# A change to a kernel

A Trainium2 kernel in raw Bass. Each change is traced through the code before it is run; then its result is given, and at the end why.

## The inputs

From the reference program:

~~~python
kernel_name = 'mk_gnn_ffn_d4_gnn_r16_22e692'
~~~

The reference program's inputs, by name, type and shape:

~~~text
x: float32 [3125, 256]
src: int32 [50000]
dst: int32 [50000]
edge_attr_256: float32 [50000, 256]
L0_gnn_W: float32 [256, 8, 32]
L0_gnn_att_src: float32 [8, 32]
L0_gnn_att_dst: float32 [8, 32]
L0_gnn_bias: float32 [256]
L0_ffn_gate_w: float32 [256, 16]
L0_ffn_gate_b: float32 [16]
L0_ffn_w1: float32 [16, 256, 512]
L0_ffn_b1: float32 [16, 512]
L0_ffn_w2: float32 [16, 512, 256]
L0_ffn_b2: float32 [16, 256]
L0_ffn_gamma: float32 [256]
L0_ffn_beta: float32 [256]
L1_gnn_W: float32 [8, 256, 32]
L1_gnn_a_src: float32 [8, 32]
L1_gnn_a_dst: float32 [8, 32]
L1_ffn_Wr: float32 [256, 8]
L1_ffn_br: float32 [8]
L1_ffn_W1: float32 [8, 256, 512]
L1_ffn_b1: float32 [8, 512]
L1_ffn_W2: float32 [8, 512, 256]
L1_ffn_b2: float32 [8, 256]
L1_ffn_gamma: float32 [256]
L1_ffn_beta: float32 [256]
L2_gnn_W1: float32 [256, 8, 32]
L2_gnn_a_src1: float32 [8, 32]
L2_gnn_a_dst1: float32 [8, 32]
L2_gnn_b1: float32 [256]
L2_gnn_W2: float32 [256, 1, 256]
L2_gnn_a_src2: float32 [1, 256]
L2_gnn_a_dst2: float32 [1, 256]
L2_gnn_b2: float32 [256]
L2_ffn_W_gat: float32 [256, 16]
L2_ffn_att_src: float32 [4, 4]
L2_ffn_att_dst: float32 [4, 4]
L2_ffn_b_gat: float32 [16]
L2_ffn_ln_gamma: float32 [16]
L2_ffn_ln_beta: float32 [16]
L2_ffn_W1: float32 [4, 256, 512]
L2_ffn_b1: float32 [4, 512]
L2_ffn_W2: float32 [4, 512, 256]
L2_ffn_b2: float32 [4, 256]
L2_ffn_edge_index: int32 [2, 65536]
L3_gnn_Wq: float32 [256, 256]
L3_gnn_bq: float32 [256]
L3_gnn_Wk: float32 [256, 256]
L3_gnn_bk: float32 [256]
L3_gnn_Wv: float32 [256, 256]
L3_gnn_bv: float32 [256]
L3_gnn_We: float32 [256, 256]
L3_gnn_Ws: float32 [256, 256]
L3_gnn_bs: float32 [256]
L3_ffn_Wr: float32 [256, 8]
L3_ffn_br: float32 [8]
L3_ffn_W1: float32 [8, 256, 256]
L3_ffn_b1: float32 [8, 256]
L3_ffn_g1: float32 [8, 256]
L3_ffn_be1: float32 [8, 256]
L3_ffn_m1: float32 [8, 256]
L3_ffn_v1: float32 [8, 256]
L3_ffn_W2: float32 [8, 256, 256]
L3_ffn_b2: float32 [8, 256]
L3_ffn_g2: float32 [8, 256]
L3_ffn_be2: float32 [8, 256]
L3_ffn_m2: float32 [8, 256]
L3_ffn_v2: float32 [8, 256]
L3_ffn_Wo: float32 [8, 256, 256]
L3_ffn_bo: float32 [8, 256]
~~~

## The kernel

This version passes the check below. Parts that the changes do not touch are left out, as marked.

~~~python
import math
from contextlib import ExitStack
import numpy as np
import concourse.bass as bass
from concourse import mybir
F32 = mybir.dt.float32
BF16 = mybir.dt.bfloat16
I32 = mybir.dt.int32
U32 = mybir.dt.uint32
ALU = mybir.AluOpType
ACT = mybir.ActivationFunctionType
AX = mybir.AxisListType
# ... lines 13 to 25 left out
SLOTS = 4
# ... lines 27 to 29 left out
NB = STEPS // BATCH
# ... lines 31 to 40 left out
CK = 16
NCK = STEPS // CK
GR = 4
# ... lines 44 to 51 left out
assert STEPS % (2 * CK) == 0 and CK * HEADS == P and CK == 4 * GR
# ... lines 53 to 64 left out
    def sem(self, name):
        return self.stack.enter_context(self.nc.semaphore(f"{self.name}_{name}"))
class Chain:
    def __init__(self, eng, sem):
        self.eng, self.sem, self.n = eng, sem, 0
# ... lines 70 to 120 left out
def edge_schedule(nc, K, src, dst, unused_rows):
# ... lines 122 to 125 left out
    with Phase(nc, "sched") as ph:
# ... lines 127 to 184 left out
        with nc.Block() as block:
            @block.gpsimd
            def _(pool):
# ... lines 188 to 195 left out
                for g in range(G4):
                    for a in range(2):
                        for n in range(2):
                            nc.gpsimd.indirect_dma_start(
                                out=lines_i[:, g, a, n, :], out_offset=None, in_=pad_d[a],
                                in_offset=bass.IndirectOffsetOnAxis(ap=line[:, g, n:n + 1], axis=0)).then_inc(rows_in, 16)
# ... lines 202 to 238 left out
            def _(act):
# ... lines 240 to 244 left out
                whole, over = divmod((STEPS * P - N_EDGES) * D // P, wide)
# ... lines 246 to 250 left out
            def _(dve):
# ... lines 252 to 320 left out
                ch.note(nc.vector.memset(K.src_t[:, STEPS:TAB], 0))
# ... lines 322 to 328 left out
                for n, to in enumerate((K.rel_t, K.bad_t, K.src_t, K.id_t, K.last_t)):
# ... lines 330 to 359 left out
def norm_stats(nc, dve, ch, y, ph, stats_done, var_ready, std_ready, eps, stat, mean, rstd, a, b):
    with dve.Fori(0, NT // UN) as i:
        for u in range(UN):
            nc.vector.bn_stats(stat[:, bass.ds(i * UN + u, 1), :].rearrange("p a s -> p (a s)"),
                               y[:, bass.ds(i * UN + u, 1), :].rearrange("p a s -> p (a s)")).then_inc(stats_done, 1)
# ... lines 365 to 380 left out
def norm_and_transpose(nc, K, name, y, xn, xnT, norm=True):
    with Phase(nc, name) as ph:
# ... lines 383 to 387 left out
        with nc.Block() as block:
            if norm:
                @block.vector
                def _(dve):
                    ch = Chain(dve, dv)
                    norm_stats(nc, dve, ch, y, ph, stats_done, var_ready, std_ready, 1e-5, stat, mean, rstd, a, b)
                    with dve.Fori(0, NT // UN) as i:
                        for u in range(UN):
                            t = i * UN + u
                            nc.vector.tensor_scalar(xn[:, bass.ds(t, 1), :].rearrange("p a s -> p (a s)"),
                                                    y[:, bass.ds(t, 1), :].rearrange("p a s -> p (a s)"),
                                                    mean[:, bass.ds(t, 1)], rstd[:, bass.ds(t, 1)],
# ... lines 400 to 411 left out
            def _(act):
# ... lines 413 to 415 left out
                with act.Fori(0, NT // UN) as i:
                    for u in range(UN):
                        act.wait_ge(turned, i * UN + u + 1)
                        nc.scalar.copy(xnT[:, :, bass.ds((i * UN + u) * P, P)], ps[u][:]).then_inc(kept, 1)
class TileNorm:
# ... lines 421 to 433 left out
    def rows(self, dve, g):
        ts = self.groups[g]
        at = slice(ts[0], ts[-1] + 1)
        dve.wait_ge(self.stats_done, ts[-1] + 1)
        row_scales(self.nc, dve, self.chain, self.var_ready, self.std_ready, self.eps, self.stat[:, at, :],
                   self.mean[:, at], self.rstd[:, at], self.a[:, at], self.b[:, at], g + 1)
# ... lines 440 to 442 left out
    def root(self, act, g):
        at = slice(self.groups[g][0], self.groups[g][-1] + 1)
        act.wait_ge(self.var_ready, g + 1)
        self.nc.scalar.activation(self.b[:, at], self.a[:, at], ACT.Sqrt).then_inc(self.std_ready, 1)
# ... lines 447 to 457 left out
class Kept:
    def __init__(self, nc, stack):
# ... lines 460 to 471 left out
        self.src_t = sb("src_t", [P, TAB], U32)
# ... lines 473 to 486 left out
def norm_project(nc, K, name, y, xn, xnT, norm, w_view, att, att_heads, h_rows, adp, own):
    with Phase(nc, name) as ph:
# ... lines 489 to 498 left out
        with nc.Block() as block:
# ... lines 500 to 503 left out
            def _(sp):
# ... lines 505 to 513 left out
                with sp.Fori(0, NT // UN) as i:
                    sp.wait_ge(h_kept, i * UN + UN)
                    sp.dma_start(h_rows[bass.ds(i * UN * P, UN * P), :].rearrange("(t p) d -> p t d", p=P),
                                 h[:, bass.ds(i * UN, UN), 0:RW]).then_inc(stored, 16)
# ... lines 518 to 521 left out
                if norm:
                    nt.stats(dve, 0)
                ch.note(nc.vector.memset(adp[:, NT], 0.0))
                if norm:
                    nt.rows(dve, 0)
                dve.wait_ge(w_in, 16 * w_loads(w_view))
                for a in range(2):
                    for c in range(DC):
                        ch.note(nc.vector.tensor_tensor(prod[:, a, c, :], w[:, c, 0:D], a_b[:, a, :], ALU.mult))
                ch.settle()
                for a in range(2):
                    ch.note(nc.vector.tensor_reduce(red[:, a], prod[:, a].rearrange("p c (h f) -> p c h f", h=att_heads), AX.X, ALU.add))
                ch.settle()
                for a in range(2):
                    to = w[:, :, D + a * HEADS:D + (a + 1) * HEADS]
                    frm = red[:, a] if att_heads == HEADS else red[:, a].to_broadcast([P, DC, HEADS])
                    nc.vector.tensor_copy(to, frm).then_inc(w_ready, 1)
                if norm:
                    nt.stats(dve, 1)
                    nt.rows(dve, 1)
                dve.wait_ge(h_kept, NT)
                near = h[:, :, RW:RW + HEADS]
                left = near
                for j in range(PIECES):
                    piece = adp[:, 0:NT, j, :]
                    ch.link(nc.vector.tensor_copy(piece, left))
                    if j + 1 < PIECES:
                        ch.link(nc.vector.tensor_tensor(rest[:], left, piece, ALU.subtract))
                        left = rest[:]
                if own is not None:
                    ch.link(nc.vector.tensor_tensor(own[:], h[:, :, HW:RW], near, ALU.add))
                    nc.vector.scalar_tensor_tensor(own[:], own[:], 0.2, own[:], ALU.mult, ALU.max)
            @block.tensor
            def _(pe):
                for t in range(AHEAD):
                    nt.turn(pe, t, norm)
                pe.wait_ge(w_ready, 2)
                for t in range(NT):
                    if t + AHEAD < NT:
                        nt.turn(pe, t + AHEAD, norm)
                    pe.wait_ge(nt.kept, t + 1)
                    if t >= UN:
                        pe.wait_ge(h_kept, t + 1 - UN)
                    for c in range(DC):
                        last = nc.tensor.matmul(ps[t % UN][:], xnT[:, c, t * P:(t + 1) * P], w[:, c, :], start=(c == 0), stop=(c == DC - 1))
                    last.then_inc(projected, 1)
            @block.scalar
            def _(act):
                if norm:
                    nt.root(act, 0)
                for t in range(AHEAD):
                    nt.keep(act, t)
                for t in range(NT):
                    if t + AHEAD < NT:
                        if norm and t + AHEAD == HEAD_TILES:
                            nt.root(act, 1)
                        nt.keep(act, t + AHEAD)
                    act.wait_ge(projected, t + 1)
                    nc.scalar.copy(h[:, t, 0:HW].rearrange("p (h c) -> p h c", c=HC)[:, :, 0:C], ps[t % UN][:, 0:D].rearrange("p (h c) -> p h c", c=C))
                    nc.scalar.copy(h[:, t, HW:RW + HEADS], ps[t % UN][:, D:D + 2 * HEADS]).then_inc(h_kept, 1)
def w_loads(w_view):
    return sum(len(w_view(c)) for c in range(DC)) + 2
class EdgeTerms:
    PER_CHUNK = 4
    WALKS = 4
    TILES = -(-N_EDGES // P)
    def __init__(self, walk, edge_attr, we, rows):
        own = self.PER_CHUNK * (NCK - 2)
        self.attr, self.we, self.rows = edge_attr, we, rows
        head = 2 if walk < self.WALKS - 1 else 1
        assert (self.WALKS - 1) * (2 + own) + own + 1 == self.TILES
        base = walk * (2 + own)
        self.first = base + (2 if head == 2 else 0)
        start = base if head == 2 else self.TILES - 1
        self.head = (start * P, min((start + head) * P, N_EDGES))
    def edges(self, c):
        start = (self.first + c * self.PER_CHUNK) * P
        return slice(start, start + self.PER_CHUNK * P)
def gat_edges(nc, K, name, h_rows, adp, acc, loops, part):
    MW = HW + (HEADS if loops else 0)
    NG4 = CK // GR
    SUM0 = 16
    SL, PER = 3, 6
    assert (NCK - 2) % PER == 0 and PER % SL == 0 and PER % 2 == 0
    with Phase(nc, name) as ph:
        stage = ph.sb("stage", [P, SL, CK, RW])
        rel_b = ph.sb("rel_b", [P, 2, CK * P], BF16)
        hotT = ph.sb("hotT", [P, CK * P], BF16)
        hot = ph.sb("hot", [P, NG4, GR, P])
        msg = ph.sb("msg", [P, 2, GR, MW])
        z = ph.sb("z", [P, CK, HEADS])
        lg = ph.sb("lg", [P, 2, CK, HEADS])
        ad = ph.sb("ad", [P, CK, HEADS])
        last_max = ph.sb("last_max", [P, 2, CK, HEADS]) if loops else None
        local = ph.sb("local", [P, 2, P])
        placed = ph.sb("placed", [P, CK, 2])
        run = ph.sb("run", [HEADS, 2 * CK])
        top = ph.sb("top", [HEADS, 2, 2 * CK])
        top_c = ph.sb("top_c", [HEADS, 1])
        f = ph.sb("f", [HEADS, 1])
        f_diag = ph.sb("f_diag", [HEADS, HEADS])
        first_hot = ph.sb("first_hot", [HEADS, P])
        spread = ph.sb("spread", [HEADS, 2, CK, HEADS])
        init = ph.sb("init", [P, 2])
        fwd = ph.sb("fwd", [P, P])
        seg_max = ph.sb("seg_max", [P, P])
        x = ph.sb("x", [P, CK, HEADS])
        ps_sum = [ph.psum(f"ps_sum{u}", [P, MW]) for u in range(GR)]
        ps_ad = ph.psum("ps_ad", [P, CK, PIECES, HEADS])
        ps_p = ph.psum("ps_p", [P, CK, HEADS])
        ps_w = ph.psum("ps_w", [P, 2 * P + 2 * CK + 2 + HEADS])
        ps_e = ph.psum("ps_e", [P, 2 * D])
        we = ph.sb("we", [P, DC, D])
        ea = ph.sb("ea", [P, 2, EdgeTerms.PER_CHUNK, D])
        eaT = ph.sb("eaT", [P, 2, DC, P])
        e_s = ph.sb("e_s", [P, 2, EdgeTerms.PER_CHUNK, D])
        head_rows = part.head[1] - part.head[0]
        head_tiles = [P] * (head_rows // P) + ([head_rows % P] if head_rows % P else [])
        NTERM = NCK - 2
        we_in, ea_turned, eaT_kept, e_made, e_kept = (ph.sem(s) for s in ("we_in", "ea_turned", "eaT_kept", "e_made", "e_kept"))
        ea_in = [ph.sem(f"ea_in{m}") for m in range(2)]
        e_stored = [ph.sem(f"e_stored{m}") for m in range(2)]
# ... lines 644 to 650 stand in the diff
                                "f_made", "diag_made", "f_placed", "inits_made", "maxed", "max_turned", "x_made", "p_made", "scaled",
                                "hot_near", "hot_built", "msg_built", "w_placed", "summed", "added", "dv"))
        with nc.Block() as block:
            @block.gpsimd
# ... lines 655 to 660 stand in the diff
                                pool.wait_ge(lg_turned, c - SL + 2)
                            elif g == 2:
                                pool.wait_ge(ends_placed, c - SL + 2)
                            elif g == 3:
# ... lines 665 to 671 stand in the diff
                    if len(head_tiles) > 1:
                        return buf[:, 1, 0:len(head_tiles), :], rows.rearrange("(u p) d -> p u d", p=P)
                    return buf[0:head_tiles[0], 1, 0, :], rows
                def store(c):
                    sp.wait_ge(e_kept, 2 * c + 3)
                    if c < 0:
                        frm, to = head_view(e_s, part.rows[part.head[0]:part.head[1], :])
                    else:
                        frm, to = e_s[:, c % 2], part.rows[part.edges(c), :].rearrange("(u p) d -> p u d", p=P)
                    sp.dma_start(to, frm).then_inc(e_stored[c % 2], 16)
                for c in range(NCK):
                    if c >= 2:
                        sp.wait_ge(hotT_built, c - 1)
                    sp.dma_start(rel_b[:, c % 2, :], over_partitions(K.rel_rows[c * CK:(c + 1) * CK, :].rearrange("s e -> (s e)"))).then_inc(rel_in[c % 2], 16)
                    if c == 0:
                        sp.dma_start(we[:], part.we.rearrange("(c p) f -> p c f", p=P)).then_inc(we_in, 16)
                        to, frm = head_view(ea, part.attr[part.head[0]:part.head[1], :])
                        sp.dma_start(to, frm).then_inc(ea_in[1], 16)
                    if c < NTERM:
                        if c >= 1:
                            sp.wait_ge(ea_turned, 2 * c - 1)
                        sp.dma_start(ea[:, c % 2], part.attr[part.edges(c), :].rearrange("(u p) d -> p u d", p=P)).then_inc(ea_in[c % 2], 16)
                    if 1 <= c < 2:
                        store(-1)
                    if 3 <= c < NTERM + 3:
                        store(c - 3)
                for c in range(NCK - 3, NTERM):
                    store(c)
                for m in range(2):
                    sp.wait_ge(e_stored[m], 16 * (NTERM // 2 + 1))
            @block.vector
            def _(dve):
                SEG2 = 2
                STEP = SEG2 + 2 + 2 + 2
                def nodes_hot(c, j, i):
                    m = i % 2
                    dve.wait_ge(rel_in[m], j * (PER // 2 * 16) + (i // 2 * 16 + 16))
                    if not (isinstance(c, int) and c == 0):
                        dve.wait_ge(expanded, c)
                    nc.vector.tensor_scalar(hotT[:], rel_b[:, m, :], K.row[:], None, ALU.is_equal).then_inc(hotT_built, 1)
                def logits(c, j, i):
# ... lines 713 to 719 stand in the diff
                    nc.vector.scalar_tensor_tensor(lg[:, m], z[:], 0.2, z[:], ALU.mult, ALU.max).then_inc(lg_made, 1)
                def tile_ends(c, i, add):
                    cut_f, cut_r = (cut[:, bass.ds(c, 1), :].rearrange("p c e -> p (c e)") for cut in (K.cuts_f, K.cuts_r))
                    dve.wait_ge(lg_turned, c + 1)
                    nc.vector.tensor_tensor_scan(local[:, 1, :], cut_f, lgT, NEG, ALU.add, ALU.max).then_inc(dv, 1)
                    add(0)
                    nc.vector.tensor_tensor_scan(local[:, 0, :][:, ::-1], cut_r, lgT[:, ::-1], NEG, ALU.add, ALU.max).then_inc(dv, 1)
                    add(1)
                    dve.wait_ge(dv, c * STEP + SEG2 + 2)
                    cols = local[:].rearrange("p a e -> p (a e)")[:, 0:2 * P:2 * P - 1]
                    nc.vector.tensor_tensor(placed[:], cols.unsqueeze(1).to_broadcast([P, CK, 2]), bcast(K.of_tile[:], 2), ALU.mult).then_inc(ends_made, 1)
                    add(2)
                    add(3)
                def tile_tops(c, i, add):
                    m = i % 2
                    link_f, link_r = (link[:, bass.ds(c, 1), :].rearrange("p c e -> p (c e)") for link in (K.links_f, K.links_r))
                    before = top[:, 1 - m, 2 * CK - 1:2 * CK]
                    dve.wait_ge(ends_placed, c + 1)
                    nc.vector.tensor_tensor_scan(run[:], link_f, ps_ends, before, ALU.add, ALU.max).then_inc(dv, 1)
                    dve.wait_ge(dv, c * STEP + SEG2 + 3)
                    nc.vector.tensor_tensor_scan(top[:, m, :][:, ::-1], link_r, run[:][:, ::-1], NEG, ALU.add, ALU.max).then_inc(dv, 1)
                    add(0)
                    dve.wait_ge(dv, c * STEP + SEG2 + 4)
                    nc.vector.scalar_tensor_tensor(top_c[:], top[:, m, 0:1], link_f[:, 0:1], before, ALU.add, ALU.max).then_inc(topc_made, 1)
                    by_end = top[:, m, :].rearrange("h (k j) -> h j k", j=2)
                    nc.vector.tensor_tensor(spread[:], bcast(by_end, HEADS), K.head_of[:].unsqueeze(1).to_broadcast([HEADS, 2, CK, HEADS]),
                                            ALU.mult).then_inc(tops_spread, 1)
                    for u in range(1, GR):
                        add(u)
                def edge_maxima(c, i, add):
                    cut_f, cut_r = (cut[:, bass.ds(c, 1), :].rearrange("p c e -> p (c e)") for cut in (K.cuts_f, K.cuts_r))
                    nc.vector.tensor_scalar(first_hot[:], K.col[0:HEADS, :], K.first_rel[:, bass.ds(c, 1)], None, ALU.is_equal)
                    dve.wait_ge(inits_made, c + 1)
                    nc.vector.tensor_copy(init[:], ps_init).then_inc(dv, 1)
                    add(0)
                    dve.wait_ge(dv, c * STEP + SEG2 + 5)
                    nc.vector.tensor_tensor_scan(fwd[:], cut_f, lgT, init[:, 0:1], ALU.add, ALU.max).then_inc(dv, 1)
                    add(1)
                    dve.wait_ge(f_made, c + 1)
                    nc.vector.scalar_tensor_tensor(f_diag[:], K.ident[0:HEADS, 0:HEADS], f[:], K.ident[0:HEADS, 0:HEADS], ALU.mult, ALU.subtract).then_inc(diag_made, 1)
                    dve.wait_ge(dv, c * STEP + SEG2 + 6)
                    nc.vector.tensor_tensor_scan(seg_max[:][:, ::-1], cut_r, fwd[:][:, ::-1], init[:, 1:2], ALU.add, ALU.max).then_inc(maxed, 1)
                    add(2)
                    add(3)
                def exponents(c, i):
                    m = i % 2
                    dve.wait_ge(max_turned, c + 1)
                    by_edge = maxT.rearrange("p (k h) -> p k h", h=HEADS)
                    if loops:
                        nc.vector.tensor_tensor(last_max[:, m], by_edge, bcast(K.last_t[:, bass.ds(c * CK, CK)], HEADS), ALU.mult)
                    nc.vector.tensor_tensor(x[:], lg[:, m], by_edge, ALU.subtract).then_inc(x_made, 1)
                def weigh(c, i, g):
                    if g == 0:
                        dve.wait_ge(p_made, c + 1)
                    dve.wait_ge(summed, c * CK + (GR * g + SUM0 - GR))
                    nc.vector.tensor_tensor(msg[:, g % 2, :, 0:HW].rearrange("p u (h c) -> p u h c", c=HC),
                                            stage[:, i % SL, g * GR:(g + 1) * GR, 0:HW].rearrange("p u (h c) -> p u h c", c=HC),
                                            bcast(ps_p[:, g * GR:(g + 1) * GR, :], HC), ALU.mult).then_inc(msg_built, 1)
                def rescale(c, blk):
                    dve.wait_ge(f_placed, c + 1)
                    dve.wait_ge(added, c * CK + GR)
                    to = acc[:, bass.ds(blk, 1), 0:HW].rearrange("p a (h c) -> p (a h) c", c=HC)
                    nc.vector.scalar_tensor_tensor(to, bcast(ps_f, HC), 1.0, to, ALU.add, ALU.mult).then_inc(scaled, 1)
                def adds(c, g, blks):
                    def add(u):
                        t = g * GR + u
                        if t == 0:
                            dve.wait_ge(scaled, c + 1)
                        dve.wait_ge(summed, c * CK + (t + 1 + SUM0))
                        dve.wait_ge(added, c * CK + (t + GR))
                        to = acc[:, bass.ds(blks[t], 1), :].rearrange("p a d -> p (a d)")
                        nc.vector.tensor_tensor(to, to, ps_sum[u][:], ALU.add).then_inc(added, 1)
                    return add
                def chunk(c, j, i, after):
                    weigh(c, i, 0)
                    blks = block_ids(nc, mybir.EngineType.DVE, K, c)
                    rescale(c, blks[0])
                    if after >= 1:
                        logits(c + 1, j, i + 1)
                    for g, step in enumerate((tile_ends, tile_tops, edge_maxima)):
# ... lines 800 to 802 left out
                        else:
                            for u in range(GR):
# ... lines 805 to 809 left out
                    for u in range(GR):
                        adds(c, GR - 1, blks)(u)
# ... lines 812 to 814 left out
                dve.sem_inc(added, GR)
# ... lines 816 to 821 left out
                with dve.Fori(0, (NCK - 2) // PER) as j:
                    for i in range(PER):
                        chunk(j * PER + i, j, i, 2)
                chunk(NCK - 2, (NCK - 2) // PER, 0, 1)
                chunk(NCK - 1, (NCK - 2) // PER, 1, 0)
            @block.scalar
            def _(act):
                def edges_hot(c, g):
                    if not (isinstance(c, int) and c == 0):
                        act.wait_ge(summed, c * CK + (GR * g + GR + SUM0 - CK))
                    for u in range(GR):
                        t = c * CK + (g * GR + u)
                        ins = nc.scalar.activation(hot[:, g, u, :], K.col[:], ACT.Abs, bias=K.nrel_t[:, bass.ds(t, 1)])
                    ins.then_inc(hot_near, 1)
                    act.wait_ge(hot_near, c * NG4 + g + 1)
                    nc.scalar.activation(hot[:, g], hot[:, g], ACT.Relu, bias=K.ones[:, 0:1], scale=-1.0).then_inc(hot_built, 1)
                def last_maxima(c, m, g):
                    if loops:
                        act.wait_ge(summed, c * CK + (GR * g + SUM0 - GR))
                        nc.scalar.copy(msg[:, g % 2, :, HW:MW], last_max[:, m, g * GR:(g + 1) * GR, :]).then_inc(w_placed, 1)
# ... lines 842 to 855 left out
                def chunk(c, m, after, j=None):
                    last_maxima(c, m, 0)
                    for g in range(1, NG4):
# ... lines 859 to 890 left out
            def _(pe):
# ... lines 892 to 906 left out
                def expand(c, m, blks):
# ... lines 908 to 910 left out
                    for u in range(CK):
                        last = nc.tensor.matmul(ps_ad[:, u].rearrange("p j h -> p (j h)"), hotT[:, u * P:(u + 1) * P],
                                                adp[:, bass.ds(blks[u], 1)].rearrange("p a j h -> p (a j h)"), start=True, stop=True)
# ... lines 914 to 931 left out
                def scatter(c, g, first=0, end=GR):
                    if first == 0:
                        pe.wait_ge(hot_built, c * NG4 + g + 1)
                        if loops:
                            pe.wait_ge(w_placed, c * NG4 + g + 1)
                        pe.wait_ge(msg_built, c * NG4 + g + 1)
                    for u in range(first, end):
                        pe.wait_ge(added, c * CK + (g * GR + u + 1))
                        nc.tensor.matmul(ps_sum[u][:], hot[:, g, u, :], msg[:, g % 2, u, :], start=True, stop=True).then_inc(summed, 1)
                def chunk(c, m, after, j=None):
# ... lines 942 to 956 left out
                    scatter(c, 3, 0, GR // 2)
# ... lines 958 to 960 left out
                    scatter(c, 3, GR // 2)
# ... lines 962 to 986 left out
def block_ids(nc, engine, K, c):
    _, ids = nc.values_load_multi_w_load_instructions(K.blk_row[0:1, bass.ds(c * CK, CK)], engines=(engine,), min_val=0, max_val=NT,
                                                            skip_runtime_bounds_check_because="edge_schedule counts the blocks that a step is past: 0 to NT whatever the edges are")
# ... lines 990 to 1101 left out
def aggregate_values(nc, K, name, L, accs, edge_rows):
# ... lines 1103 to 1108 left out
    with Phase(nc, name) as ph:
# ... lines 1110 to 1116 left out
        gathered = [ph.sem(f"gathered{m}") for m in range(SLOTS)]
        with nc.Block() as block:
            @block.sync
            def _(sp):
                for n in range(NB):
# ... lines 1122 to 1124 left out
                    sp.dma_start(stage[:, n % SLOTS], edge_rows[n * BATCH:(n + 1) * BATCH].rearrange("s p d -> p s d")).then_inc(gathered[n % SLOTS], 16)
            @block.vector
            def _(dve):
                nc.vector.memset(accs[0], 0.0).then_inc(zeroed, 1)
                def weigh(n):
                    dve.wait_ge(gathered[n % SLOTS], 16 * (n // SLOTS + 1))
# ... lines 1131 to 1133 left out
                def add(n, ids):
                    for u in range(BATCH):
# ... lines 1136 to 1141 left out
                        to = accs[u % 2][:, bass.ds(ids[n % 2 * BATCH + u], 1), :].rearrange("p a d -> p (a d)")
# ... lines 1143 to 1151 left out
            def _(pool):
                nc.gpsimd.memset(accs[1], 0.0).then_inc(zeroed, 1)
                for n in range(NB):
                    pool.wait_ge(gathered[n % SLOTS], 16 * (n // SLOTS + 1))
# ... lines 1156 to 1186 left out
def finish_edges(nc, K, name, accs, eps):
    acc = accs[0]
    with Phase(nc, name) as ph:
# ... lines 1190 to 1192 left out
        dv, inv_made, far = (ph.sem(s) for s in ("dv", "inv_made", "far"))
        by_head = acc[:, 0:NT, 0:D].rearrange("p t (h c) -> p t h c", c=C)
        with nc.Block() as block:
# ... lines 1196 to 1208 left out
            def _(pool):
                ch = Chain(pool, far)
# ... lines 1211 to 1214 left out
def finish_gat(nc, K, name, acc, eps, bias, out, relu=False, add=True, own_rows=None, own=None):
    with Phase(nc, name) as ph:
# ... lines 1217 to 1223 left out
        dv, bias_in, own_in, to_exp, exp_made, inv_made, far = (
            ph.sem(s) for s in ("dv", "bias_in", "own_in", "to_exp", "exp_made", "inv_made", "far"))
# ... lines 1226 to 1228 left out
        with nc.Block() as block:
# ... lines 1230 to 1241 left out
            def _(pool):
                ch = Chain(pool, far)
# ... lines 1244 to 1305 left out
def gat_nodes(nc, K, name, heads, w_view, att, att_heads, src_x, norm=True):
# ... lines 1307 to 1310 left out
def gat_layer(nc, K, name, w_view, att, att_heads, eps, bias, part, relu=False):
# ... lines 1312 to 1331 left out
GN = GT * P
HALF = GN // 2
NG = NT // GT
# ... lines 1335 to 1562 left out
def experts(nc, K, name, xnT, acc, gates, E, w1, b1, w2, func, F, picked=None, af=None, b2=None):
# ... lines 1564 to 1568 left out
    PER = 2 * NG
    with Phase(nc, name) as ph:
# ... lines 1571 to 1587 left out
        with nc.Block() as block:
            @block.sync
            def _(sp):
                def load(j, last):
                    for a in range(2):
# ... lines 1593 to 1597 left out
                        sp.dma_start(b1_s[:, a:a + 1, :], b1[bass.ds(e, 1)].rearrange("e (c p) -> p e c", p=P)).then_inc(w_in[a], 16)
                        sp.dma_start(w1_s[:, a], w1[bass.ds(e, 1)].rearrange("a (c p) f -> p (a c) f", p=P)).then_inc(w_in[a], 16)
                        sp.dma_start(w2_s[:, a], w2[bass.ds(e, 1)].rearrange("a (c p) d -> p (a c) d", p=P)).then_inc(w_in[a], 16)
# ... lines 1601 to 1606 left out
            def _(pe):
                pe.sem_inc(y_done, Y0)
                def hidden(u, v, j):
# ... lines 1610 to 1612 left out
                    for n in range(tiles_a):
                        f, half = n // 2, n % 2
                        pe.wait_ge(h_kept, u * tiles_a + n + 1)
                        for c in range(DC):
                            at, cols = g * GN + half * HALF, half_cols(g, half)
                            last = nc.tensor.matmul(psa[n % NA][:, 0:cols], w1_s[:, a, c, f * P:(f + 1) * P], xnT[:, c, at:at + cols],
# ... lines 1619 to 1635 left out
                def pair(j, last):
                    for v in range(PER):
                        if v < PER - 1:
                            hidden(j * PER + v + 1, v + 1, j)
                        elif not last:
                            hidden(j * PER + v + 1, 0, j + 1)
                        output(j * PER + v, v)
                pairs(pe, pair)
            @block.scalar
            def _(act):
# ... lines 1646 to 1649 left out
                def pair(j, last):
                    for v in range(PER):
                        u = j * PER + v
# ... lines 1653 to 1663 left out
            def _(dve):
# ... lines 1665 to 1668 left out
                def pair(j, last):
                    for v in range(PER):
                        if af is not None and v == 1:
                            af.shift(dve, K)
                        for t in range(GT):
                            r = (j * PER + v) * GT + t
# ... lines 1675 to 1679 left out
                            nc.vector.scalar_tensor_tensor(acc[:, tile, :], psb[(v * GT + t) % 2][:], gates[:, tile, bass.ds(j * 2 + v // NG, 1)],
# ... lines 1681 to 1685 left out
def route_pairs(nc, K, name, lg, gates, w, slot, plan):
    E = MOE_E
    with Phase(nc, name) as ph:
# ... lines 1689 to 1698 left out
        at = ph.sb("at", [P, NT, E])
# ... lines 1700 to 1714 left out
        with nc.Block() as block:
            @block.vector
            def _(dve):
# ... lines 1718 to 1756 left out
                ch.link(nc.vector.tensor_tensor(at[:], ps_within[:], upto[:].rearrange("p e t -> p t e"), ALU.add))
                for a in range(2):
                    ch.note(nc.vector.tensor_tensor(picked[:, a], sel[:, a], at[:], ALU.mult))
# ... lines 1760 to 1781 left out
def dispatch_pairs(nc, K, name, gates, b2, slot, acc, pair_rows):
    E = MOE_E
    with Phase(nc, name) as ph:
# ... lines 1785 to 1790 left out
        with nc.Block() as block:
            @block.gpsimd
            def _(pool):
                for t in range(NT):
                    for a in range(2):
                        nc.gpsimd.indirect_dma_start(out=pair_rows, out_offset=bass.IndirectOffsetOnAxis(ap=slot[:, a, t:t + 1], axis=0),
                                                     in_=acc[:, t, :], in_offset=None).then_inc(sent[t // UN], 16)
# ... lines 1798 to 1826 left out
def sorted_experts(nc, K, name, plan, pair_rows, out_rows, w1, b1, w2, func):
    E, F, R, NB = MOE_E, 512, MOE_R, 4
# ... lines 1829 to 1831 left out
    with Phase(nc, name) as ph:
# ... lines 1833 to 1852 left out
        with nc.Block() as block:
# ... lines 1854 to 1886 left out
            def _(pe):
# ... lines 1888 to 1895 left out
                def hidden(i):
# ... lines 1897 to 1903 left out
                    for c in range(DC):
                        last = nc.tensor.matmul(psh[i % 2][:], xT[:, i % 2, c, :],
                                                w1_s[:, bass.ds(shelf[i], 1), c * F:(c + 1) * F].rearrange("p a f -> p (a f)"), start=(c == 0), stop=(c == DC - 1))
# ... lines 1907 to 1914 left out
                def output(i):
# ... lines 1916 to 1918 left out
                    for f in range(FC):
                        last = nc.tensor.matmul(psy[i % 2][:], hT[:, i % 2, f, :],
                                                w2_s[:, bass.ds(shelf[i], 1), f * D:(f + 1) * D].rearrange("p a d -> p (a d)"), start=(f == 0), stop=(f == FC - 1))
# ... lines 1922 to 1958 left out
            def _(act):
                act.wait_ge(b_in, 16)
                for i in range(MOE_T):
# ... lines 1962 to 1966 left out
                    for f in range(FC):
                        ins = nc.scalar.activation(hT[:, i % 2, f, :], pst[i % 2][:, f, :], func,
                                                   bias=b1_s[:, bass.ds(of[i % GL], 1), f:f + 1].rearrange("p a f -> p (a f)"))
                    ins.then_inc(hT_made, 1)
def combine_pairs(nc, K, name, slot, w, out_rows, acc, af):
    NB = 8
    with Phase(nc, name) as ph:
# ... lines 1974 to 1977 left out
        with nc.Block() as block:
# ... lines 1979 to 1982 left out
            def _(pool):
                for n in range(2 * NT):
# ... lines 1985 to 1987 left out
                    nc.gpsimd.indirect_dma_start(out=y[:, n % NB, :], out_offset=None, in_=out_rows,
                                                 in_offset=bass.IndirectOffsetOnAxis(ap=slot[:, a, t:t + 1], axis=0)).then_inc(y_in[n % NB], 16)
# ... lines 1990 to 2024 left out
def norm_affine_add(nc, K, name, y, af):
    near = 18
    with Phase(nc, name) as ph:
# ... lines 2028 to 2031 left out
        var_ready, std_ready, dv, scaled, rows_made, far, placed, summed = (
            ph.sem(s) for s in ("var_ready", "std_ready", "dv", "scaled", "rows_made", "far", "placed", "summed"))
        with nc.Block() as block:
# ... lines 2035 to 2049 left out
            def _(pool):
                ch = Chain(pool, far)
# ... lines 2052 to 2143 left out
def edge_values(nc, K, name, kv_rows, val_rows, q, L, scale):
    EB = 4
# ... lines 2146 to 2148 left out
    with Phase(nc, name) as ph:
# ... lines 2150 to 2163 left out
        with nc.Block() as block:
            @block.gpsimd
            def _(pool):
                for n in range(NBE):
# ... lines 2168 to 2170 left out
                    for u in range(EB):
                        nc.gpsimd.indirect_dma_start(out=kv[:, m, u, :], out_offset=None, in_=kv_rows,
                                                     in_offset=bass.IndirectOffsetOnAxis(ap=K.src_t[:, n * EB + u:n * EB + u + 1], axis=0)).then_inc(kv_in[m], 16)
            @block.sync
            def _(sp):
                def load(n):
                    m = n % UB
                    _, firsts = nc.values_load_multi_w_load_instructions(
                        K.e0_row[0:1, n * EB:(n + 1) * EB], engines=(mybir.EngineType.SP,), min_val=0, max_val=(STEPS - 1) * P,
                        skip_runtime_bounds_check_because="a step's first edge is at most P times its number")
                    if n >= UB:
                        sp.wait_ge(v_made, n - UB + 1)
                    for u, first in enumerate(firsts):
                        sp.dma_start(e[:, m, u, :], K.e_rows[bass.ds(first, P), :]).then_inc(e_in[m], 16)
# ... lines 2185 to 2210 left out
            def _(pe):
                for n in range(NBE):
# ... lines 2213 to 2218 left out
                    for u in range(EB):
                        last = nc.tensor.matmul(ps_q[2 * s + u // 2][:, u % 2, :], hot[:, s, u * P:(u + 1) * P],
                                                q[:, bass.ds(ids[n % 4 * EB + u], 1), :].rearrange("p a d -> p (a d)"), start=True, stop=True)
# ... lines 2222 to 2250 left out
def three_layer_experts(nc, K, name, xnT, acc, gates, E, w, vec, bo, out):
    NA = 4
    TA = 2 * DC
    PER = 2 * NG
    PAIRS = E // 2
    names = ("b1", "g1", "be1", "m1", "v1", "b2", "g2", "be2", "m2", "v2")
    with Phase(nc, name) as ph:
# ... lines 2258 to 2275 left out
        with nc.Block() as block:
            @block.sync
            def _(sp):
                gb.load(sp)
                def load(j):
                    for a in range(2):
# ... lines 2282 to 2284 left out
                        for n in range(3):
                            sp.dma_start(w_s[n][:, a], w[n][bass.ds(e, 1)].rearrange("a (c p) f -> p (a c) f", p=P)).then_inc(w_in[a], 16)
# ... lines 2287 to 2296 left out
            def _(dve):
# ... lines 2298 to 2320 left out
                def pair(j):
                    dve.wait_ge(h_kept, j * (PER * 2 * TA) + NA)
                    for a, frm in enumerate((scale, shift)):
                        for l in range(2):
                            nc.vector.tensor_copy(sc_pair[:, a, l], frm[:, l, bass.ds(j * 2, 2), :]).then_inc(pair_set, 1)
                    for v in range(PER):
                        for t in range(GT):
                            r = (j * PER + v) * GT + t
# ... lines 2329 to 2331 left out
                            nc.vector.scalar_tensor_tensor(acc[:, tile, :], psb[(v * GT + t) % 2][:], gates[:, tile, bass.ds(j * 2 + v // NG, 1)],
# ... lines 2333 to 2335 left out
            def _(pe):
                pe.sem_inc(y_done, Y0)
                def hidden(l, u, v, j):
# ... lines 2339 to 2341 left out
                    for n in range(TA):
# ... lines 2343 to 2347 left out
                        at, cols = half * HALF, half_cols(g, half)
                        for c in range(DC):
                            rhs = xnT[:, c, g * GN + at:g * GN + at + cols] if l == 0 else hT[0][:, v % 2, c, at:at + cols]
# ... lines 2351 to 2361 left out
                def pair(j):
                    for v in range(PER):
                        u = j * PER + v
# ... lines 2365 to 2368 left out
                    output(j * PER + PER - 1, PER - 1)
# ... lines 2370 to 2374 left out
            def _(act):
# ... lines 2376 to 2382 left out
                def pair(j):
                    act.wait_ge(pair_set, j * 4 + 4)
                    for v in range(PER):
                        u = j * PER + v
# ... lines 2387 to 2399 left out
GB = 8
# ... lines 2401 to 2486 left out
def gate_edges(nc, K, name, edge_index, nb, top, src_rows, agg):
# ... lines 2488 to 2490 left out
    HALF = GB // 2
    with Phase(nc, name) as ph:
# ... lines 2493 to 2524 left out
        with nc.Block() as block:
# ... lines 2526 to 2536 left out
            def _(pool):
                pool.wait_ge(tables, 1)
                for n in range(NBG):
                    if n >= 4:
                        pool.wait_ge(weighed, n - 3)
                    for u in range(GB):
                        nc.gpsimd.indirect_dma_start(out=srow[:, n % 4, u, :], out_offset=None, in_=src_rows,
                                                     in_offset=bass.IndirectOffsetOnAxis(ap=idx[:, n * GB + u:n * GB + u + 1], axis=0)).then_inc(s_in[n % 4], 16)
# ... lines 2545 to 2727 left out
        K = Kept(nc, stack)
# ... lines 2729 to 2809 left out
~~~

## The check

Each version is built for the chip and then run in the instruction-level simulator with its race detector on. The run must end, and the outputs must be finite and agree with the reference within bounds. A version can fail by a data race, a semaphore race, a deadlock, NaN or inf, wrong values, a read of memory that it has not written, or a refusal by the build. The simulator fills memory that was never written with NaN and refuses most reads of bytes that still belong to an earlier tile. The race detector takes semaphore waits and drains, with what follows from them, as order. Queue order serves between TensorE's matmuls and transposes, except in the row-tile case below; on another engine it does not order a compute instruction's write after an earlier compute instruction's read, whatever the distance. It also counts as data races, when nothing orders them, two engines on one PSUM bank and 32-partition quadrant, reads included; two matmuls from different row tiles of one tiling mode into one bank and quadrant; and two Pool instructions in which different Q7 cores both read or both write the same 16 partitions, the cores being counted from each operand's start partition. A wait on an engine's compute instruction covers its earlier compute instructions. Most reads of SBUF or PSUM bytes last written under another tensor's name are refused, padding included.

## Change 1, to the kernel above

~~~diff
--- before.py
+++ after.py
@@ -644,7 +644,7 @@
         lgT, maxT, ps_ends = ps_w[:, 0:P], ps_w[:, P:2 * P], ps_w[0:HEADS, 2 * P:2 * P + 2 * CK]
         ps_init, ps_f = ps_w[:, 2 * P + 2 * CK:2 * P + 2 * CK + 2], ps_w[:, 2 * P + 2 * CK + 2:]
         rel_in = [ph.sem(f"rel_in{m}") for m in range(2)]
-        gathered = [ph.sem(f"gathered{m}") for m in range(SL)]
+        gathered = [[ph.sem(f"gathered{m}_{g}") for g in range(NG4)] for m in range(SL)]
         (cleared, hotT_built, expanded, lg_made, lg_turned, ends_made, ends_placed, topc_made, tops_spread, f_made, diag_made, f_placed,
          inits_made, maxed, max_turned, x_made, p_made, scaled, hot_near, hot_built, msg_built, w_placed, summed, added, dv) = (
             ph.sem(s) for s in ("cleared", "hotT_built", "expanded", "lg_made", "lg_turned", "ends_made", "ends_placed", "topc_made", "tops_spread",
@@ -655,6 +655,9 @@
             def _(pool):
                 for c in range(NCK):
                     for g in range(NG4):
+                        if c or g:
+                            past, at = divmod(c * NG4 + g - 1, NG4)
+                            pool.wait_ge(gathered[past % SL][at], 16 * GR * (past // SL + 1))
                         if c >= SL:
                             pool.wait_ge(msg_built, NG4 * (c - SL) + g + 1)
                             if g == 1:
@@ -665,7 +668,7 @@
                                 pool.wait_ge(inits_made, c - SL + 2)
                         for u in range(g * GR, (g + 1) * GR):
                             nc.gpsimd.indirect_dma_start(out=stage[:, c % SL, u, :], out_offset=None, in_=h_rows,
-                                                         in_offset=bass.IndirectOffsetOnAxis(ap=K.src_t[:, c * CK + u:c * CK + u + 1], axis=0)).then_inc(gathered[c % SL], 16)
+                                                         in_offset=bass.IndirectOffsetOnAxis(ap=K.src_t[:, c * CK + u:c * CK + u + 1], axis=0)).then_inc(gathered[c % SL][g], 16)
             @block.sync
             def _(sp):
                 def head_view(buf, rows):
@@ -713,7 +716,8 @@
                     m = i % 2
                     dve.wait_ge(expanded, c + 1)
                     nc.vector.tensor_reduce(ad[:], ps_ad[:].rearrange("p k j h -> p k h j"), AX.X, ALU.add).then_inc(dv, 1)
-                    dve.wait_ge(gathered[i % SL], j * (PER // SL * 16 * CK) + (i // SL * 16 * CK + 16 * CK))
+                    for g in range(NG4):
+                        dve.wait_ge(gathered[i % SL][g], j * (PER // SL * 16 * GR) + (i // SL * 16 * GR + 16 * GR))
                     dve.wait_ge(dv, c * STEP + 1)
                     nc.vector.tensor_tensor(z[:], stage[:, i % SL, :, HW:RW], ad[:], ALU.add).then_inc(dv, 1)
                     dve.wait_ge(dv, c * STEP + 2)
~~~

### Trace

1. The diff, hunk by hunk.
   - Hunk 1: `gathered` in `gat_edges` goes from SL=3 semaphores to a 3 by NG4 table. CK=16 and GR=4 give NG4=4, so 12 semaphores.
   - Hunk 2: Pool gains a wait before each group except the very first, on the previous group's semaphore.
   - Hunk 3: each gather into `stage[:, c % SL, u, :]` increments `gathered[c % SL][g]` by 16.
   - Hunk 4: `logits` on DVE waits on four semaphores instead of one before it reads `stage`.

2. Is there room for the semaphores, and are their names distinct? The printed list of this phase has 5 single ones, `ea_in` 2, `e_stored` 2, `rel_in` 2 and 25 names, which is 36, plus 12 for 48. The Trainium skill's overview gives 256 per core. `ph.sem` enters each into the phase's stack, and `f"gathered{m}_{g}"` gives twelve different names. `NG4` is set at the top of the function, before the table. No memory is added, so no space sum is needed.

3. Index and value of the Pool wait: `past, at = divmod(c * NG4 + g - 1, NG4)`.
   - c=0, g=0 is skipped.
   - c=0, g=1: past 0, at 0, `gathered[0][0]` >= 64. The four gathers u=0..3 have just been issued, giving 4*16=64.
   - c=1, g=0: divmod(3,4) is (0,3), `gathered[0][3]` >= 64, from u=12..15 of chunk 0.
   - c=4, g=2: divmod(17,4) is (4,1), `gathered[1][1]` >= 64*(4//3+1)=128, from chunks 1 and 4.
   - c=NCK-1, g=3: past NCK-1, at 2, a count of 64 per visit of that slot.
   Every target equals the total already issued to that semaphore, so it is neither short nor unreachable.

4. The DVE target: `j * (PER // SL * 16 * GR) + (i // SL * 16 * GR + 16 * GR)` is 128j + 64(i//3) + 64. For c=6j+i, c//3 is 2j+i//3, so it is 64(c//3+1).
   - c=0: 64 on `gathered[0][0..3]`.
   - c=4: i=4, 128 on slot 1.
   - Loop tail, i=5 calls `logits(c + 1, j, i + 1)` with i=6: slot 0, 128j+192, which is the target of chunk 6j+6.
   - After the loop, `chunk(NCK - 2, ..., 0, 1)` calls `logits` with i=1: 128j+64 on slot 1, correct as NCK-2 is a multiple of 6.
   The runtime expression is the same affine form in j with another constant.

5. Can a partial count of mixed DMAs satisfy a wait? The DMA page of the Trainium skill warns that two DMAs sharing one semaphore can fill each other's intermediate counts. Here four DMAs share one, but the wait asks for all four sums of 16, which needs every one landed. The remaining question is the next visit's increments. Chunk c+3 group g is issued only after `pool.wait_ge(msg_built, NG4 * c + g + 1)`. That `msg_built` comes from `weigh(c, i, g)`, which in DVE order follows `logits` of chunk c and its four waits. Pool's own wait on (c,g) stands at the next group, long before it issues (c+3,g). So no later increment can reach either wait.

6. Are all `stage` reads still covered? `z` reads all 16 steps, and all four semaphores are waited on immediately before it. `weigh` reads one group of the same slot, later on DVE, so the earlier waits cover it. Writers: reuse of a slot keeps the `msg_built` gates and the extra `lg_turned`, `ends_placed` and `inits_made` gates unchanged. `z` of chunk c precedes `weigh(c,0)`, whose increment carries DVE's earlier instructions.

7. Could the added Pool wait close a cycle? It depends only on gathers already issued from the queue, and their completion needs nothing further from Pool. DVE in chunk c needs gather c+1. Its group 3 asks for `msg_built` 4(c-2)+4 and `inits_made` >= c, that is through chunk c-1, already behind DVE. Its new wait needs (c+1,2), whose gates are equally old. The chain runs backwards only.

8. Leftover uses: lines 800 to 821 and the ACT and PE remainders are left out; the printed `stage` readers are only `logits` and `weigh`, both on DVE, and no printed line indexes the old flat list.

9. Weighing: counts agree at first, wrap and last trips, and the serialised gathers cost overlap only. The riskiest access is the `z` read of `stage`, closed by the four full-count waits. The forecast is a pass.

Verdict before the run: it passes the check (chance of passing: 95 in 100).

### Result

The version passed the check. It also gave the right result on a Trainium2 chip.

## Why change 1 passed

A near version failed with a semaphore race:

~~~text
SemaphoreRace: Pool (I-983) waits for semaphore $152 l0_edges_gathered0 >= 16, which can be met by Pool (I-977) (incremented it to 16) and also by Pool (I-980) (incremented it to 32): on hardware the wait may pass after either.
~~~

From that version to this one:

~~~diff
--- before.py
+++ after.py
@@ -603,5 +603,4 @@
     SUM0 = 16
     SL, PER = 3, 6
-    IN_FLIGHT = 2
     assert (NCK - 2) % PER == 0 and PER % SL == 0 and PER % 2 == 0
     with Phase(nc, name) as ph:
@@ -646,5 +645,5 @@
         ps_init, ps_f = ps_w[:, 2 * P + 2 * CK:2 * P + 2 * CK + 2], ps_w[:, 2 * P + 2 * CK + 2:]
         rel_in = [ph.sem(f"rel_in{m}") for m in range(2)]
-        gathered = [ph.sem(f"gathered{m}") for m in range(SL)]
+        gathered = [[ph.sem(f"gathered{m}_{g}") for g in range(NG4)] for m in range(SL)]
         (cleared, hotT_built, expanded, lg_made, lg_turned, ends_made, ends_placed, topc_made, tops_spread, f_made, diag_made, f_placed,
          inits_made, maxed, max_turned, x_made, p_made, scaled, hot_near, hot_built, msg_built, w_placed, summed, added, dv) = (
@@ -657,4 +656,7 @@
                 for c in range(NCK):
                     for g in range(NG4):
+                        if c or g:
+                            past, at = divmod(c * NG4 + g - 1, NG4)
+                            pool.wait_ge(gathered[past % SL][at], 16 * GR * (past // SL + 1))
                         if c >= SL:
                             pool.wait_ge(msg_built, NG4 * (c - SL) + g + 1)
@@ -666,9 +668,6 @@
                                 pool.wait_ge(inits_made, c - SL + 2)
                         for u in range(g * GR, (g + 1) * GR):
-                            far, at = divmod(c * CK + u - IN_FLIGHT, CK)
-                            if far >= 0:
-                                pool.wait_ge(gathered[far % SL], 16 * (CK * (far // SL) + at + 1))
                             nc.gpsimd.indirect_dma_start(out=stage[:, c % SL, u, :], out_offset=None, in_=h_rows,
-                                                         in_offset=bass.IndirectOffsetOnAxis(ap=K.src_t[:, c * CK + u:c * CK + u + 1], axis=0)).then_inc(gathered[c % SL], 16)
+                                                         in_offset=bass.IndirectOffsetOnAxis(ap=K.src_t[:, c * CK + u:c * CK + u + 1], axis=0)).then_inc(gathered[c % SL][g], 16)
             @block.sync
             def _(sp):
@@ -718,5 +717,6 @@
                     dve.wait_ge(expanded, c + 1)
                     nc.vector.tensor_reduce(ad[:], ps_ad[:].rearrange("p k j h -> p k h j"), AX.X, ALU.add).then_inc(dv, 1)
-                    dve.wait_ge(gathered[i % SL], j * (PER // SL * 16 * CK) + (i // SL * 16 * CK + 16 * CK))
+                    for g in range(NG4):
+                        dve.wait_ge(gathered[i % SL][g], j * (PER // SL * 16 * GR) + (i // SL * 16 * GR + 16 * GR))
                     dve.wait_ge(dv, c * STEP + 1)
                     nc.vector.tensor_tensor(z[:], stage[:, i % SL, :, HW:RW], ad[:], ALU.add).then_inc(dv, 1)
~~~

The easiest place to break was the new Pool wait on gathers still in flight. It holds because each wait asks for everything issued so far to its semaphore: `pool.wait_ge(gathered[past % SL][at], 16 * GR * (past // SL + 1))` is 64 on the first visit, after four gathers of 16 each. A sum that needs every increment cannot be met by a different subset. The next visit's gathers come only after `msg_built`, which follows DVE's own four waits in `logits`.

The near version had one semaphore per slot and waited per gather, staying two behind: `far, at = divmod(c * CK + u - IN_FLIGHT, CK)`. Before gather u=2 it waited for 16 while gathers 0 and 1, both on `gathered[0]`, had been issued. Gather 1 could bring the count to 16 without gather 0. The message says so: `l0_edges_gathered0 >= 16` can be met by I-977 or by I-980; that these are gathers 0 and 1 is likely.

The rule is in the message, and the DMA page of the Trainium skill agrees: DMAs in flight on one semaphore fill each other's counts. The passing version gives each group its own semaphore, `.then_inc(gathered[c % SL][g], 16)`, and waits only for whole groups.

The trace in hindsight. Step 5 decided it: four DMAs share a semaphore, but the wait needs the sum of all four, and no later increment can reach it. Steps 3 and 4 recount correctly: 64 at c=0, 128 for past 4, 128j+192 for i=6. Step 2's 48 printed names also hold.

Step 7 holds as well: before it issues (c+1,3) Pool waits on (c+1,2), whose gates are `msg_built` 4(c-2)+3 and `ends_placed` c. DVE's added waits in `logits` ask for all four groups, (c+1,3) included, and the gates of that group are `msg_built` 4(c-2)+4 and `inits_made` c, as the step itself gives.

Step 8 leaves lines 800 to 821 unread, where the first `logits` call is not printed; the simulator pass and the chip result settle that doubt for those runs.

To carry over. When a wait is added on a semaphore shared by several DMAs in flight, check that every increment which its target does not count is ordered after the wait, or after the increments that the wait counts.
